# A change to a kernel

A Trainium2 kernel in Tile. Each change is traced through the code before it is run; then its result is given, and at the end why.

## The inputs

The reference program's inputs, by name, type and shape:

~~~text
x: float32 [8, 128, 64, 64]
L0_conv_off_w: float32 [27, 128, 3, 3]
L0_conv_off_b: float32 [27]
L0_conv_w: float32 [128, 128, 3, 3]
L0_conv_b: float32 [128]
L0_conv_gamma: float32 [128]
L0_conv_beta: float32 [128]
L1_conv_gate_w: float32 [4, 128]
L1_conv_gate_b: float32 [4]
L1_conv_gate_bias: float32 [4]
L1_conv_expert_w: float32 [4, 128, 128, 3, 3]
L1_conv_expert_b: float32 [4, 128]
L1_conv_shared_w: float32 [128, 128, 3, 3]
L1_conv_shared_b: float32 [128]
~~~

## The kernel

This version passes the check below. Parts that the changes do not touch are left out, as marked.

~~~python
from contextlib import ExitStack
import concourse.bass as bass
import concourse.tile as tile
from concourse import mybir
from concourse._compat import with_exitstack
from concourse.masks import make_identity
F32 = mybir.dt.float32
I32 = mybir.dt.int32
AF = mybir.ActivationFunctionType
ALU = mybir.AluOpType
AX = mybir.AxisListType
PSUM = bass.MemoryType.PSUM
DRAM = bass.MemoryType.DRAM
P = 128
H = W = 64
HW = H * W
HP = WP = H + 2
TAPS = 9
CH = 512
NCH = HW // CH
NE = 4
TOPK = 2
GN_EPS = 1e-5
BN_EPS = 1e-5
REACH = 2.0
SW = 8
NS = W // SW
NB = HW // NS // P
# ... lines 29 to 45 left out
NQ = HP * WP // P
TQ = 4
MARGIN = WP + 1
@with_exitstack
def deform_moe_conv(
# ... lines 51 to 62 left out
    expert_w: bass.AP,
    expert_b: bass.AP,
    shared_w: bass.AP,
# ... lines 66 to 70 left out
):
    nc = tc.nc
    B = x.shape[0]
    const = ctx.enter_context(tc.tile_pool(name="const", bufs=1))
    small = ctx.enter_context(tc.tile_pool(name="small", bufs=2))
    ydram = ctx.enter_context(tc.tile_pool(name="ydram", bufs=1, space=DRAM))
    gsel = const.tile([P, 32, 4], F32, name="gsel")
# ... lines 78 to 85 left out
    )
    gsel = gsel.rearrange("p a b -> p (a b)")
    nhalf = const.tile([P, 1], F32, name="nhalf")
    nc.gpsimd.memset(nhalf, -0.5)
    ident = const.tile([P, P], F32, name="ident")
    make_identity(nc, ident)
    db_sb = const.tile([P, 1], F32, name="db_sb")
    gamma_sb = const.tile([P, 1], F32, name="gamma_sb")
    beta_sb = const.tile([P, 1], F32, name="beta_sb")
    offb_sb = const.tile([P, 1], F32, name="offb_sb")
    lower = const.tile([P, NE, NE], F32, name="lower")
    nc.gpsimd.memset(lower, 1.0)
    nc.gpsimd.affine_select(
        out=lower, in_=lower, compare_op=ALU.is_gt, fill=0.0, base=0,
        pattern=[[1, NE], [-1, NE]], channel_multiplier=0,
    )
    gw_sb = const.tile([P, NE], F32, name="gw_sb")
    gb_sb = const.tile([P, NE], F32, name="gb_sb")
# ... lines 104 to 123 stand in the diff
        nc.vector.tensor_tensor(d, mv[:, 0:1], pm[:, 0:1], ALU.subtract)
        e = small.tile([P, 1], F32, name="e")
        nc.vector.scalar_tensor_tensor(e, d, d, mv[:, 1:2], ALU.mult, ALU.add)
        yield
        pv = ps.tile([P, CH], F32, name="pv", tag=tag)
        nc.tensor.matmul(pv[:, 0:1], lhsT=gsel, rhs=e, start=True, stop=True)
        gm = small.tile([P, 1], F32, name="gm")
        nc.vector.tensor_tensor(gm, mv[:, 0:1], d, ALU.subtract)
        scale = small.tile([P, 1], F32, name="scale")
        rsqrt(scale, pv[:, 0:1], GN_EPS)
        yield
        shift = small.tile([P, 1], F32, name="shift")
        nc.vector.scalar_tensor_tensor(shift, gm, -1.0, scale, ALU.mult, ALU.mult)
        pooled = small.tile([P, 1], F32, name="pooled")
        nc.vector.tensor_tensor(pooled, d, scale, ALU.mult)
        made.extend((scale, shift, pooled, gm))
    def idle(n):
        for _ in range(n):
            yield
    def padded(pool, name):
        t = pool.tile([P, HP, WP], F32, name=name)
        nc.vector.memset(t[:, 0, :], 0.0)
        nc.vector.memset(t[:, HP - 1, :], 0.0)
        nc.vector.memset(t[:, 1 : HP - 1, 0:1], 0.0)
        nc.vector.memset(t[:, 1 : HP - 1, WP - 1 : WP], 0.0)
        return t
    def by_windows():
        with ExitStack() as st:
            a1 = st.enter_context(tc.tile_pool(name="a1", bufs=1))
            a2 = st.enter_context(tc.tile_pool(name="a2", bufs=2))
            a3 = st.enter_context(tc.tile_pool(name="a3", bufs=3))
            a4 = st.enter_context(tc.tile_pool(name="a4", bufs=2))
            a5 = st.enter_context(tc.tile_pool(name="a5", bufs=2))
            a6 = st.enter_context(tc.tile_pool(name="a6", bufs=1))
            dram = st.enter_context(tc.tile_pool(name="dram", bufs=1, space=DRAM))
            ps_a = st.enter_context(tc.tile_pool(name="ps_a", bufs=2, space=PSUM))
            ps_o = st.enter_context(tc.tile_pool(name="ps_o", bufs=1, space=PSUM))
            ps_v = st.enter_context(tc.tile_pool(name="ps_v", bufs=3, space=PSUM))
            ps_y = st.enter_context(tc.tile_pool(name="ps_y", bufs=1, space=PSUM))
            st.enter_context(tc.manual_schedule())
            offw_sb = a6.tile([P, TAPS, 32], F32, name="offw_sb")
            dw_sb = a6.tile([P, TAPS, P], F32, name="dw_sb")
            base = a6.tile([P, 32], F32, name="base")
            grid = a6.tile([P, HAT], F32, name="grid")
            xs = a1.tile([P, HP, W], F32, name="xs")
            part = lambda c: xs[:, 1 + 8 * c : 9 + 8 * c, :].rearrange("p h w -> p (h w)")
            warm = const.tile([P, 1], F32, name="warm")
            nc.scalar.activation(warm, nhalf, AF.Sigmoid)
            for c in range(NCH):
# ... lines 173 to 207 left out
            def load(b, engine, n):
                for c in range(0, NCH, n):
                    engine.dma_start(
                        out=xs[:, 1 + 8 * c : 1 + 8 * (c + n), :].rearrange("p h w -> p (h w)"),
                        in_=x[b, :, c * CH : (c + n) * CH],
                    )
                    yield
            def positions(b, h):
                if h == 0:
                    made[b] = (
                        a2.tile([P, 2, NB, 4, 32], F32, name="om"),
                        a2.tile([P, NS, TAPS, NB], F32, name="msk"),
                    )
                return made[b]
            def transform(h, vt, *engines):
                e1, e2, e0, e3 = engines
                n = W // 4
                c0 = W // 2 * h
                even = lambda a, m: xs[:, :, c0 + a : c0 + a + 2 * m - 1 : 2]
                odd = lambda a, m: xs[:, :, c0 + a + 1 : c0 + a + 2 * m : 2]
                e1.tensor_tensor(vt[:, 1], even(0, n), odd(0, n), ALU.add)
                e2.tensor_tensor(vt[:, 2], odd(0, n), even(0, n), ALU.subtract)
                yield
                if h == 0:
                    e0.tensor_tensor(
                        vt[:, 0, :, 1:], odd(0, n - 1), odd(2, n - 1), ALU.subtract
                    )
                    e0.tensor_scalar(vt[:, 0, :, 0:1], odd(0, 1), -1.0, None, ALU.mult)
                    e3.tensor_tensor(vt[:, 3], even(0, n), even(2, n), ALU.subtract)
                else:
                    e0.tensor_tensor(vt[:, 0], odd(-2, n), odd(0, n), ALU.subtract)
                    e3.tensor_tensor(
                        vt[:, 3, :, : n - 1], even(0, n - 1), even(2, n - 1), ALU.subtract
                    )
                    e0.tensor_copy(vt[:, 3, :, n - 1 : n], even(2 * n - 2, 1))
# ... lines 243 to 256 left out
            def offsets(pc):
                half = a1.tile([P, H, SW // 2], F32, name="ohalf")
# ... lines 259 to 271 left out
            def turn(oc):
                po = ps_a.tile([P, NB, 4, 32], F32, name="po", tag="aux")
# ... lines 274 to 279 left out
            def reaches(b, h, flat):
                nc.vector.tensor_reduce(
                    reach[:, 2 * b + h : 2 * b + h + 1], flat[:, :, 0:18], AX.XY, ALU.max,
                    apply_absolute_value=True,
                )
            def place(b, h, flat):
                nc.vector.tensor_tensor(
                    made[b][0][:, h].rearrange("p a b c -> p (a b) c"), flat,
                    base.unsqueeze(1).to_broadcast([P, 4 * NB, 32]), ALU.add,
                )
            def mask(b, h):
                om, msk = made[b]
# ... lines 292 to 295 left out
            def table(b, engine, ps, tag):
                v = tables[b % 2].rearrange("(x r) (y c) -> r x y c", r=2, c=P)
                pairs = HP // 2
                for j0 in range(0, pairs, 4):
                    n = min(4, pairs - j0)
                    px = ps.tile([P, 4, P], F32, name="px", tag=tag)
                    for i in range(n):
                        r = 2 * (j0 + i)
                        nc.tensor.transpose(
                            px[:, i, :],
                            xs[:, r : r + 2, :].rearrange("p h w -> p (h w)"), ident,
                        )
                    tq = a2.tile([P, 4, P], F32, name="tq", bufs=5)
                    nc.scalar.copy(tq[:, :n, :], px[:, :n, :])
                    for r in range(2):
                        engine.dma_start(
                            out=v[r, 3 : 3 + W, 1 + j0 : 1 + j0 + n, :],
                            in_=tq[r * W : (r + 1) * W, :n, :],
                        )
                    yield
                tabled.add(b)
            def prepare(b):
                pace = 1 if b == 1 else 2
                stats = small.tile([P, NCH, 6], F32, name="stats")
                for c in range(NCH):
                    nc.vector.bn_stats(stats[:, c, :], part(c))
# ... lines 322 to 328 stand in the diff
                for c in range(NCH):
                    nc.scalar.activation(
                        part(c), part(c), AF.Identity, bias=shift, scale=scale
                    )
                    yield
                def half(h):
                    positions(b, h)
                    vt = a1.tile([P, 4, HP, W // 4], F32, name="vt")
                    yield from transform(h, vt, nc.vector, nc.gpsimd, nc.vector, nc.gpsimd)
                    if h == 1 and b + 1 < B:
                        loading.append(later(b + 1))
                    yield from idle(3)
                    got = []
                    for _ in convolve(vt, got):
                        yield from idle(pace)
                    for oc in offsets(*got):
                        yield
                    yield from idle(3)
                    flat = turn(oc)
                    reaches(b, h, flat)
                    place(b, h, flat)
                    yield
                    mask(b, h)
                    yield
                yield from half(0)
                yield from idle(2)
                for _ in table(b, nc.gpsimd, ps_a, "aux"):
                    yield from idle(pace)
                yield from half(1)
            def later(b):
                yield from idle(6)
                yield from load(b, nc.gpsimd, 2)
            def begin(coming):
                stats = small.tile([P, NCH, 6], F32, name="stats")
# ... lines 363 to 369 stand in the diff
                        nc.scalar.activation(
                            part(c), part(c), AF.Identity, bias=shift, scale=scale
                        )
                    else:
                        nc.vector.tensor_scalar(
                            part(c), part(c), scale, shift, ALU.mult, ALU.add
                        )
                positions(0, 0)
                tabling = table(0, nc.sync, ps_v, "pv")
                for _ in range(4):
                    next(tabling)
                vt = a1.tile([P, 4, HP, W // 4], F32, name="vt")
                run(transform(0, vt, nc.vector, nc.vector, nc.vector, nc.gpsimd))
                got = []
                for _ in convolve(vt, got):
                    for _ in range(2):
                        next(tabling, None)
                n = 4 * HP * W // 4
                vt = a5.tile([P, TAPS, CH], F32, name="val").rearrange("p k n -> p (k n)")
                vt = vt[:, :n].rearrange("p (k r t) -> p k r t", k=4, r=HP)
                run(transform(1, vt, nc.vector, nc.vector, nc.vector, nc.vector))
                run(load(1, nc.gpsimd, 2))
                wins[0] = windows(0)
                for oc in offsets(*got):
                    pass
# ... lines 395 to 398 left out
                next(hatting)
                mask(0, 0)
                for _ in range(2):
                    next(coming)
                run(hatting)
                smats[0] = matrix()
                room = a5.tile([P, TAPS, CH], F32, name="val").rearrange("p k n -> p (k n)")
# ... lines 406 to 408 left out
                room = a1.tile([P, 4, HP, W // 4], F32, name="vt")
                room = room.rearrange("p k r t -> p (k r t)")
                tps = [a3.tile([P, NSP], F32, name="tp") for _ in range(NQC - 1)]
# ... lines 412 to 418 left out
                got = []
# ... lines 420 to 449 left out
            def windows(i):
# ... lines 451 to 453 left out
                for h in range(2):
                    n = WIN // 2
                    src = bass.AP(
# ... lines 457 to 534 left out
            made = {}
# ... lines 536 to 553 left out
            def run(steps):
                for _ in steps:
                    pass
# ... lines 557 to 564 left out
            coming = rest()
# ... lines 566 to 594 left out
                            py = ps_y.tile([P, CH], F32, name="py")
# ... lines 596 to 609 left out
    def by_gathering():
        with ExitStack() as st:
            a1 = st.enter_context(tc.tile_pool(name="f1", bufs=1))
            a2 = st.enter_context(tc.tile_pool(name="f2", bufs=2))
# ... lines 614 to 617 left out
            ps_x = st.enter_context(tc.tile_pool(name="fx", bufs=1, space=PSUM))
            ps_t = st.enter_context(tc.tile_pool(name="ft", bufs=2, space=PSUM))
            ps_y = st.enter_context(tc.tile_pool(name="fy", bufs=2, space=PSUM))
            offw_sb = a1.tile([P, TAPS, 32], F32, name="foffw_sb")
            nc.sync.dma_start(out=offw_sb, in_=off_w)
            dw_sb = a1.tile([P, TAPS, P], F32, name="fdw_sb")
            nc.sync.dma_start(out=dw_sb, in_=dw)
            pad = padded(a1, "fpad")
            base = a1.tile([P, NT, 27], F32, name="fbase")
            gi = a1.tile([P, NT, 3, 3], I32, name="gi", tag="fl_i")
            bb = a1.tile([P, 27], F32, name="bb")
            nc.sync.dma_start(out=bb, in_=off_row.partition_broadcast(P))
            for half in range(2):
                rows = slice(64 * half, 64 * half + 64)
                nc.gpsimd.iota(
                    gi[rows], pattern=[[2, NT], [1, 3], [0, 3]], base=half - 1,
# ... lines 634 to 636 left out
            gj = a1.tile([P, NT, 3, 3], I32, name="gj", tag="fl_i")
            for half in range(2):
                rows = slice(64 * half, 64 * half + 64)
                nc.gpsimd.iota(
                    gj[rows], pattern=[[0, NT], [0, 3], [1, 3]], base=-1, channel_multiplier=1
# ... lines 642 to 644 left out
            nc.vector.tensor_tensor(
                base, base, bb.unsqueeze(1).to_broadcast([P, NT, 27]), ALU.add
            )
            table = dram.tile([MARGIN + HP * WP, 4 * P], F32, name="ftable")
            v = table.rearrange("r (s c) -> r s c", c=P)
            stat_d = dram.tile([B, P, NCH * 6], F32, name="stat_d")
            rest = HP * WP - NQ * P
            zeros = a1.tile([MARGIN, P], F32, name="fzeros")
            nc.gpsimd.memset(zeros, 0.0)
            for s in range(4):
                nc.sync.dma_start(out=v[:MARGIN, s, :], in_=zeros)
                r0 = MARGIN + NQ * P - s // 2 * WP - s % 2
                end = MARGIN + HP * WP
                nc.sync.dma_start(out=v[r0 : r0 + rest, s, :], in_=zeros[:rest])
                if r0 + rest < end:
                    nc.sync.dma_start(out=v[r0 + rest : end, s, :], in_=zeros[: end - r0 - rest])
            with tc.For_i(0, B, 1) as b:
                nc.sync.dma_start(
                    out=pad[:, 1 : H + 1, 1 : W + 1],
                    in_=x[bass.ds(b, 1)].rearrange("o c (h w) -> (o c) h w", w=W),
                )
                stats = small.tile([P, NCH, 6], F32, name="fstats")
# ... lines 667 to 673 stand in the diff
                    part = pad[:, 1 + 8 * c : 9 + 8 * c, 1 : W + 1]
                    nc.scalar.activation(part, part, AF.Identity, bias=shift, scale=scale)
                wts = a1.tile([P, NT, TAPS, 4], F32, name="wts")
                idx = a1.tile([P, NT, TAPS], I32, name="idx")
                for h in range(2):
                    po = ps_o.tile([P, TH, 32], F32, name="po")
                    for c in range(TH // TPC):
                        pc = ps_o.tile([32, CH], F32, name="pc")
                        r = 8 * (h * (TH // TPC) + c)
                        for k in range(TAPS):
                            ky, kx = divmod(k, 3)
                            nc.tensor.matmul(
                                pc,
                                lhsT=offw_sb[:, k, :],
                                rhs=pad[:, r + ky : r + ky + 8, kx : kx + W],
                                start=(k == 0),
                                stop=(k == TAPS - 1),
                            )
                        oc = a2.tile([32, CH], F32, name="oc", bufs=1)
# ... lines 693 to 698 left out
                    ts = slice(h * TH, (h + 1) * TH)
                    om = a1.tile([P, TH, 27], F32, name="fom")
                    nc.vector.tensor_tensor(om, po[:, :, 0:27], base[:, ts, :], ALU.add)
# ... lines 702 to 704 left out
                    nc.vector.tensor_scalar(pos, pos, -1.0, float(H), ALU.max, ALU.min)
                    fl_i = a1.tile([P, TH, 18], I32, name="fl_i")
                    nc.vector.tensor_copy(fl_i, pos)
                    fl = a1.tile([P, TH, 18], F32, name="fl")
                    nc.vector.tensor_copy(fl, fl_i)
                    up = a1.tile([P, TH, 18], F32, name="up")
                    nc.vector.tensor_tensor(up, fl, pos, ALU.is_gt)
                    nc.vector.tensor_tensor(fl, fl, up, ALU.subtract)
                    nc.vector.tensor_scalar(fl, fl, float(H - 1), None, ALU.min)
                    nc.vector.tensor_tensor(pos, pos, fl, ALU.subtract)
                    nc.vector.tensor_scalar(up, pos, -1.0, 1.0, ALU.mult, ALU.add)
                    lin = a1.tile([P, TH, TAPS], F32, name="lin")
                    nc.vector.scalar_tensor_tensor(
                        lin, fl[:, :, 0:9], float(WP), fl[:, :, 9:18], ALU.mult, ALU.add
                    )
                    nc.vector.tensor_scalar(
                        idx[:, ts, :], lin, float(MARGIN + WP + 1), None, ALU.add
# ... lines 722 to 734 left out
                for q in range(0, NQ, TQ):
                    n = min(TQ, NQ - q)
                    tq = a2.tile([P, TQ, P], F32, name="ftq")
                    px = ps_x.tile([P, 4, P], F32, name="px")
# ... lines 739 to 742 left out
                    for s in range(4):
                        r0 = MARGIN + q * P - s // 2 * WP - s % 2
# ... lines 745 to 749 left out
                for g in range(NCH):
                    py = ps_y.tile([P, CH], F32, name="py")
                    for k in range(TAPS):
                        pt = ps_t.tile([P, TPC, P], F32, name="pt")
                        for j in range(TPC):
# ... lines 755 to 765 left out
                            nc.scalar.activation(
                                acc, quad[:, 0:P], AF.Copy, scale=wts[:, t, k, 0:1]
                            )
                            for s in range(1, 4):
                                nc.vector.scalar_tensor_tensor(
                                    acc, quad[:, s * P : (s + 1) * P], wts[:, t, k, s : s + 1],
                                    acc, ALU.mult, ALU.add,
                                )
                            nc.tensor.transpose(pt[:, j, :], acc, ident)
                        val = ap4.tile([P, CH], F32, name="fval", bufs=2)
                        nc.scalar.copy(val, pt.rearrange("p j c -> p (j c)"))
                        nc.tensor.matmul(
                            py, lhsT=dw_sb[:, k, :], rhs=val, start=(k == 0),
                            stop=(k == TAPS - 1),
                        )
                    y = ap4.tile([P, NS, 8, SW], F32, name="fyt", bufs=2)
                    nc.scalar.activation(
                        y.rearrange("p s r c -> p r s c"),
                        py.rearrange("p (r s c) -> p r s c", r=8, s=NS),
                        AF.Identity, bias=db_sb,
                    )
                    nc.vector.bn_stats(yst[:, g, :], y.rearrange("p s r c -> p (s r c)"))
                    nc.sync.dma_start(
                        out=y_g[bass.ds(b, 1)].rearrange(
                            "o c (s r) -> (o c) s r", s=NS
                        )[:, :, 64 * g : 64 * g + 64],
                        in_=y.rearrange("p s r c -> p s (r c)"),
                    )
                nc.sync.dma_start(
                    out=stat_d[bass.ds(b, 1)].rearrange("o p n -> (o p) n"),
                    in_=yst.rearrange("p a b -> p (a b)"),
                )
            for b in range(B):
                nc.sync.dma_start(
                    out=ystats[:, b * NCH : (b + 1) * NCH, :].rearrange("p a b -> p (a b)"),
# ... lines 801 to 895 stand in the diff
                mine = biased.unsqueeze(2).to_broadcast([P, NE, NE])
# ... lines 897 to 905 stand in the diff
                wd = small.tile([P, NE], F32, name="wd")
                nc.vector.scalar_tensor_tensor(
                    wd, rank, TOPK - 0.5, score, ALU.is_lt, ALU.mult
                )
# ... lines 910 to 1022 stand in the diff
    with tc.If(is_far > 0):
        by_gathering()
        mixtures(y_g)
def kernel(**inputs):
    import numpy as _np
    import concourse.bacc as _bacc
    import concourse.tile as _tile
    from concourse import mybir as _mybir
    from concourse.bass_utils import run_bass_kernel_spmd as _run
    a = {k.replace("_conv_", "_"): _np.asarray(v) for k, v in inputs.items()}
    x = a["x"]
    batch, ch, hh, ww = x.shape
    rows = list(range(0, 18, 2)) + list(range(1, 18, 2)) + list(range(18, 27))
    taps = lambda w: w.reshape(w.shape[0], w.shape[1], 9)
    off_w = _np.zeros((ch, 9, 32), x.dtype)
    off_w[:, :, :27] = taps(a["L0_off_w"])[rows].transpose(1, 2, 0)
    off_b = _np.zeros((4, 32), x.dtype)
    off_b[:, :27] = a["L0_off_b"][rows]
    pix, tap = _np.arange(P)[:, None], _np.arange(9)[None, :]
    wbase = _np.zeros((P, 32), x.dtype)
    wbase[:, 0:9] = pix // SW % 2 + tap // 3 + 2
    wbase[:, 9:18] = pix % SW + tap % 3 + 2
    q = _np.arange(WR)
    wgrid = _np.concatenate([q % 4 * 2 + q // 4, _np.arange(WCX)]).astype(x.dtype)
    laid = [
# ... lines 1048 to 1050 left out
        ("dw", taps(a["L0_w"]).transpose(1, 2, 0)),
# ... lines 1052 to 1057 left out
        ("expert_w", a["L1_expert_w"].reshape(4, ch, ch, 9).transpose(2, 0, 3, 1)),
        ("expert_b", a["L1_expert_b"].T),
        ("shared_w", taps(a["L1_shared_w"]).transpose(1, 2, 0)),
        ("shared_b", a["L1_shared_b"].reshape(-1, 1)),
        ("off_row", a["L0_off_b"][rows].reshape(1, 27)),
# ... lines 1063 to 1084 left out
~~~

## The check

Each version is built for the chip and then run in the instruction-level simulator with its race detector on. The run must end, and the outputs must be finite and agree with the reference within bounds. A version can fail by a data race, a semaphore race, a deadlock, NaN or inf, wrong values, a read of memory that it has not written, or a refusal by the build. The simulator fills memory that was never written with NaN and refuses most reads of bytes that still belong to an earlier tile. Tile gives a tile its slot at its first write; tiles of one tag take their slots in the order in which the code first writes them, while other ready work may be reordered; a deadlock over slots is found when the kernel is built. The race detector takes semaphore waits and drains, with what follows from them, as order. Queue order serves between TensorE's matmuls and transposes, except in the row-tile case below; on another engine it does not order a compute instruction's write after an earlier compute instruction's read, whatever the distance. It also counts as data races, when nothing orders them, two engines on one PSUM bank and 32-partition quadrant, reads included; two matmuls from different row tiles of one tiling mode into one bank and quadrant; and two Pool instructions in which different Q7 cores both read or both write the same 16 partitions, the cores being counted from each operand's start partition. A wait on an engine's compute instruction covers its earlier compute instructions. Most reads of SBUF or PSUM bytes last written under another tensor's name are refused, padding included.

## Change 1, to the kernel above

~~~diff
--- before.py
+++ after.py
@@ -104,20 +104,16 @@
     gbias_sb = const.tile([P, NE], F32, name="gbias_sb")
     eb_sb = const.tile([P, NE], F32, name="eb_sb")
     sb_sb = const.tile([P, 1], F32, name="sb_sb")
-    border = const.tile([P, 2 * WP], F32, name="border")
-    nc.gpsimd.memset(border, 0.0)
     y_w = [ydram.tile([P, HW], F32, name=f"y_w{b}") for b in range(B)]
     y_g = ydram.tile([B, P, HW], F32, name="y_g")
     ystats = const.tile([P, B * NCH, 6], F32, name="ystats")
+    xmv = const.tile([P, B, 2], F32, name="xmv")
     reach = const.tile([P, B * 2], F32, name="reach")
     def rsqrt(dst, var, eps):
         ve = small.tile([P, 1], F32, name="ve")
         nc.vector.tensor_scalar(ve, var, eps, None, ALU.add)
         nc.gpsimd.tensor_tensor(dst, ve, nhalf, ALU.pow)
-    def group_affine(stats, ps, tag, made):
-        mv = small.tile([P, 2], F32, name="mv")
-        nc.vector.bn_aggr(mv, stats)
-        yield
+    def group_affine(mv, ps, tag, made):
         pm = ps.tile([P, CH], F32, name="pm", tag=tag)
         nc.tensor.matmul(pm[:, 0:1], lhsT=gsel, rhs=mv[:, 0:1], start=True, stop=True)
         d = small.tile([P, 1], F32, name="d")
@@ -322,7 +318,9 @@
                     yield
                 yield from idle(2 if b > 1 else 1)
                 affine = []
-                for _ in group_affine(stats, ps_a, "aux", affine):
+                nc.vector.bn_aggr(xmv[:, b, :], stats)
+                yield from idle(2)
+                for _ in group_affine(xmv[:, b, :], ps_a, "aux", affine):
                     yield from idle(2)
                 scale, shift = affine[:2]
                 yield
@@ -363,7 +361,8 @@
                 for c in range(NCH):
                     nc.vector.bn_stats(stats[:, c, :], part(c))
                 affine = []
-                run(group_affine(stats, ps_a, "aux", affine))
+                nc.vector.bn_aggr(xmv[:, 0, :], stats)
+                run(group_affine(xmv[:, 0, :], ps_a, "aux", affine))
                 scale, shift = affine[:2]
                 for c in range(NCH):
                     if c in (1, 4, 6):
@@ -667,7 +666,9 @@
                 for c in range(NCH):
                     nc.vector.bn_stats(stats[:, c, :], pad[:, 1 + 8 * c : 9 + 8 * c, 1 : W + 1])
                 affine = []
-                for _ in group_affine(stats, ps_x, "px", affine):
+                mv = small.tile([P, 2], F32, name="fmv")
+                nc.vector.bn_aggr(mv, stats)
+                for _ in group_affine(mv, ps_x, "px", affine):
                     pass
                 scale, shift = affine[:2]
                 for c in range(NCH):
@@ -801,95 +802,44 @@
                     in_=stat_d[b],
                 )
     def mixtures(ys):
-        ymv = const.tile([P, 2], F32, name="ymv")
-        nc.vector.bn_aggr(ymv, ystats)
-        yscale = const.tile([P, 1], F32, name="yscale")
-        rsqrt(yscale, ymv[:, 1:2], BN_EPS)
-        nc.vector.tensor_tensor(yscale, yscale, gamma_sb, ALU.mult)
-        yshift = const.tile([P, 1], F32, name="yshift")
-        nc.vector.tensor_tensor(yshift, ymv[:, 0:1], yscale, ALU.mult)
-        nc.vector.tensor_tensor(yshift, beta_sb, yshift, ALU.subtract)
         with ExitStack() as st:
-            b0 = st.enter_context(tc.tile_pool(name="b0", bufs=4))
+            b4 = st.enter_context(tc.tile_pool(name="b4", bufs=4))
             b1 = st.enter_context(tc.tile_pool(name="b1", bufs=1))
             b2 = st.enter_context(tc.tile_pool(name="b2", bufs=2))
             b3 = st.enter_context(tc.tile_pool(name="b3", bufs=3))
             ps_s = st.enter_context(tc.tile_pool(name="ps_s", bufs=2, space=PSUM))
-            ps_m = st.enter_context(tc.tile_pool(name="ps_m", bufs=3, space=PSUM))
-            sw_sb = b1.tile([P, TAPS, P], F32, name="sw_sb")
-            ew_sb = b1.tile([P, NE, TAPS, P], F32, name="ew_sb")
+            ps_m = st.enter_context(tc.tile_pool(name="ps_m", bufs=2, space=PSUM))
+            st.enter_context(tc.manual_schedule())
             QR = 16
-            RC = 8
+            NQ = H // QR
+            QN = QR * W
+            TW = W // 4
             VR = H // 2 + 2
+            ORDER = (1, 3, 2, 4, 0, 5)
+            def run(steps):
+                for _ in steps:
+                    pass
             def load(b, q):
-                yt = b0.tile([P, NS, QR * SW], F32, name="yt")
+                yt = b4.tile([P, NS, QR * SW], F32, name="yt")
                 nc.sync.dma_start(
                     out=yt,
                     in_=ys[b].rearrange("p (s n) -> p s n", s=NS)[
                         :, :, q * QR * SW : (q + 1) * QR * SW
                     ],
                 )
-                xt = b0.tile([P, QR, W], F32, name="xt")
-                nc.sync.dma_start(
-                    out=xt.rearrange("p h w -> p (h w)"),
-                    in_=x[b, :, q * QR * W : (q + 1) * QR * W],
-                )
-                return yt, xt
-            def residual(b, made):
-                add = nc.gpsimd if b else nc.vector
-                early = b > 1
-                stats = small.tile([P, NCH, 6], F32, name="stats")
-                x1 = b3.tile([P, HP, WP], F32, name="x1")
-                loads = [load(b, 0), load(b, 1)]
-                yield
-                for q in range(H // QR):
-                    yt, xt = loads[q]
-                    part = x1[:, 1 + q * QR : 1 + (q + 1) * QR, 1 : W + 1]
-                    nc.scalar.activation(
-                        part.rearrange("p r (s c) -> p r s c", c=SW),
-                        yt.rearrange("p s (r c) -> p r s c", c=SW),
-                        AF.Relu, bias=yshift, scale=yscale,
-                    )
-                    yield
-                    add.tensor_tensor(part, part, xt, ALU.add)
-                    if q + 2 < H // QR:
-                        loads.append(load(b, q + 2))
-                        if b == 0 and q == 1:
-                            nc.sync.dma_start(out=sw_sb, in_=shared_w)
-                            nc.sync.dma_start(out=ew_sb, in_=expert_w)
-                    yield
-                    for c in range(2):
-                        nc.vector.bn_stats(
-                            stats[:, 2 * q + c, :], part[:, c * RC : (c + 1) * RC, :]
-                        )
-                    yield from idle(2 if early else 1)
-                affine = []
-                for _ in group_affine(stats, ps_s, "pss", affine):
-                    yield from idle(3 if early else 1)
-                scale, _, pooled, gm = affine
-                yield from idle(2 if early else 0)
+                return yt.rearrange("p s (r c) -> p s r c", c=SW)
+            def quarter(x1, q):
+                return x1[:, q * QN : (q + 1) * QN]
+            def in_strips(part):
+                return part.rearrange("p (r s c) -> p s r c", s=NS, c=SW)
+            def gate(got):
                 pg = ps_s.tile([P, NE], F32, name="pg", tag="pss")
                 nc.tensor.matmul(
-                    pg, lhsT=pooled.to_broadcast([P, P]), rhs=gw_sb, start=True, stop=True
-                )
-                nc.scalar.activation(
-                    x1[:, 0 : HP : HP - 1, :], border.rearrange("p (a b) -> p a b", a=2),
-                    AF.Identity, bias=gm,
-                )
-                nc.scalar.activation(
-                    x1[:, 1 : HP - 1, 0 : WP : WP - 1],
-                    border[:, : 2 * H].rearrange("p (a b) -> p a b", b=2), AF.Identity, bias=gm,
-                )
-                gm2 = small.tile([P, 1], F32, name="gm2")
-                nc.vector.tensor_scalar(gm2, gm, -2.0, None, ALU.mult)
-                wmix = b2.tile([P, TAPS, P], F32, name="wmix")
-                nc.vector.tensor_scalar(wmix, sw_sb, scale, None, ALU.mult)
-                yield
+                    pg, lhsT=got["pooled"].to_broadcast([P, P]), rhs=gw_sb, start=True, stop=True
+                )
                 score = small.tile([P, NE], F32, name="score")
                 nc.vector.tensor_tensor(score, pg, gb_sb, ALU.add)
                 nc.scalar.activation(score, score, AF.Sigmoid)
-                v0 = b3.tile([P, 4, VR, W // 2], F32, name="v")
-                differences(x1, v0, 0)
                 yield
                 biased = small.tile([P, NE], F32, name="biased")
                 nc.vector.tensor_tensor(biased, score, gbias_sb, ALU.add)
@@ -897,9 +847,9 @@
                 others = biased.unsqueeze(1).to_broadcast([P, NE, NE])
                 ahead = small.tile([P, NE, NE], F32, name="ahead")
                 nc.vector.tensor_tensor(ahead, others, mine, ALU.is_equal)
-                nc.vector.tensor_tensor(ahead, ahead, lower, ALU.mult)
                 more = small.tile([P, NE, NE], F32, name="more")
                 nc.vector.tensor_tensor(more, others, mine, ALU.is_gt)
+                nc.vector.tensor_tensor(ahead, ahead, lower, ALU.mult)
                 nc.vector.tensor_tensor(ahead, ahead, more, ALU.add)
                 rank = small.tile([P, NE], F32, name="rank")
                 nc.vector.tensor_reduce(rank, ahead, AX.X, ALU.add)
@@ -910,113 +860,246 @@
                 tot = small.tile([P, 1], F32, name="tot")
                 nc.vector.tensor_reduce(tot, wd, AX.X, ALU.add)
                 nc.vector.reciprocal(tot, tot)
-                nc.vector.tensor_scalar(wd, wd, tot, None, ALU.mult)
+                got["wd"] = b3.tile([P, NE], F32, name="wds")
+                nc.vector.tensor_scalar(got["wd"], wd, tot, got["scale6"], ALU.mult, ALU.mult)
+                yield
                 mb = small.tile([P, NE], F32, name="mb")
                 nc.vector.tensor_tensor(mb, eb_sb, wd, ALU.mult)
-                bmix = small.tile([P, 1], F32, name="bmix")
-                nc.vector.tensor_reduce(bmix, mb, AX.X, ALU.add)
-                nc.vector.tensor_tensor(bmix, bmix, sb_sb, ALU.add)
-                nc.vector.tensor_scalar(wd, wd, scale, None, ALU.mult)
+                bsum = small.tile([P, 1], F32, name="bsum")
+                nc.vector.tensor_reduce(bsum, mb, AX.X, ALU.add)
+                got["bmix"] = b3.tile([P, 1], F32, name="bmix")
+                nc.vector.scalar_tensor_tensor(
+                    got["bmix"], bsum, tot, sb_sb, ALU.mult, ALU.add
+                )
+            def transform(got, h):
+                img = got["x1"][:, 31 * h * W : (31 * h + VR - 1) * W]
+                img = img.rearrange("p (r w) -> p r w", w=W)
+                v = b3.tile([P, 6, VR, TW], F32, name="v")
+                nc.gpsimd.memset(v[:, :, (VR - 1) * h, :], 0.0)
+                vi = v[:, :, 1 - h : VR - h, :]
+                d = b1.tile([P, VR - 1, W], F32, name="d")
+                nc.vector.tensor_tensor(
+                    d[:, :, 1 : W - 1], img[:, :, 2:W], img[:, :, 0 : W - 2], ALU.subtract
+                )
+                yield
+                a = b1.tile([P, VR - 1, TW, 2], F32, name="a")
+                x4 = img.rearrange("p r (t k) -> p r t k", k=4)
+                nc.vector.scalar_tensor_tensor(
+                    a, x4[:, :, :, 0:2], -4.0, x4[:, :, :, 2:4], ALU.mult, ALU.add
+                )
+                yield
+                d4 = d.rearrange("p r (t k) -> p r t k", k=4)
+                for k, c in ((3, 2.0), (4, -2.0)):
+                    nc.vector.scalar_tensor_tensor(
+                        vi[:, k], d4[:, :, :, 1], c, d4[:, :, :, 2], ALU.mult, ALU.add
+                    )
+                yield
+                gm = got["gm"]
+                nc.vector.tensor_scalar(d[:, :, 0:1], img[:, :, 1:2], gm, None, ALU.subtract)
+                nc.vector.tensor_scalar(
+                    d[:, :, W - 1 : W], img[:, :, W - 2 : W - 1], -1.0, gm, ALU.mult, ALU.add
+                )
+                nc.vector.scalar_tensor_tensor(
+                    vi[:, 0:6:5].rearrange("p k r t -> p r t k"),
+                    d4[:, :, :, 0:2], -4.0, d4[:, :, :, 2:4], ALU.mult, ALU.add,
+                )
+                yield
+                a1, a2 = a[:, :, :, 0], a[:, :, :, 1]
+                nc.vector.tensor_tensor(vi[:, 2], a2, a1, ALU.subtract)
+                nc.vector.scalar_tensor_tensor(vi[:, 1], a1, got["gm6"], a2, ALU.add, ALU.add)
+                got["v"].append(v)
+            def weigh(got):
+                taps = got["wmix"].rearrange("p (y x) o -> p x y o", x=3)
+                g0, g1, g2 = (taps[:, i] for i in range(3))
+                u = b2.tile([P, 4, 3, P], F32, name="u")
+                for k, c, f in ((0, 1.0, 1.0), (2, 0.25, 0.5)):
+                    e = b1.tile([P, 3, P], F32, name="e")
+                    nc.vector.scalar_tensor_tensor(e, g0, c, g2, ALU.mult, ALU.add)
+                    for i in range(2):
+                        nc.vector.scalar_tensor_tensor(
+                            u[:, k + i], g1, f - 2 * f * i, e, ALU.mult, ALU.add
+                        )
+                    yield
+                got["u"] = {0: g0, 5: g2, **{k: u[:, k - 1] for k in range(1, 5)}}
+            def affine(got, mv):
+                made = []
+                for _ in group_affine(mv, ps_s, "pss", made):
+                    yield
+                scale, _, got["pooled"], got["gm"] = made
+                for name, src, c in (("gm6", got["gm"], 6.0), ("scale6", scale, 1 / 6)):
+                    got[name] = b3.tile([P, 1], F32, name=name)
+                    nc.vector.tensor_scalar(got[name], src, c, None, ALU.mult)
+                got["wmix"] = b3.tile([P, TAPS, P], F32, name="wmix")
+                nc.scalar.activation(got["wmix"], sw_sb, AF.Copy, scale=got["scale6"])
+            def residual(b):
+                got = image[b]
+                x1 = got["x1"] = b3.tile([P, HW], F32, name="x1")
+                yts = [load(b, q) for q in range(NQ)]
+                yield
+                rsum = small.tile([P, NQ], F32, name="rsum")
+                for q in range(NQ):
+                    nc.scalar.activation(
+                        in_strips(quarter(x1, q)), yts[q], AF.Relu, bias=yshift, scale=yscale,
+                        accum_out=rsum[:, q : q + 1],
+                    )
+                    if q % 2:
+                        half = slice((q - 1) * QN, (q + 1) * QN)
+                        nc.gpsimd.dma_start(out=x1[:, half], in_=x[b, :, half], accum_op=ALU.add)
+                    yield
+                yield from idle(2)
+                mv = small.tile([P, 2], F32, name="mv")
+                ymean = small.tile([P, 1], F32, name="ymean")
+                nc.vector.tensor_reduce(ymean, rsum, AX.X, ALU.add)
+                nc.vector.scalar_tensor_tensor(
+                    mv[:, 0:1], ymean, 1.0 / HW, xmv[:, b, 0:1], ALU.mult, ALU.add
+                )
+                minus = small.tile([P, 1], F32, name="minus")
+                nc.vector.tensor_scalar(minus, mv[:, 0:1], -1.0, None, ALU.mult)
+                yield from idle(2)
+                squares = small.tile([P, NQ], F32, name="squares")
+                for q in range(NQ):
+                    junk = b1.tile([P, QN], F32, name="junk")
+                    nc.scalar.activation(
+                        junk, quarter(x1, q), AF.Square, bias=minus,
+                        accum_out=squares[:, q : q + 1],
+                    )
+                    yield
+                yield
+                var = small.tile([P, 1], F32, name="var")
+                nc.vector.tensor_reduce(var, squares, AX.X, ALU.add)
+                nc.vector.tensor_scalar(mv[:, 1:2], var, 1.0 / HW, None, ALU.mult)
+                yield
+                for _ in affine(got, mv):
+                    yield from idle(2)
+                yield from idle(2)
+                for _ in gate(got):
+                    yield
                 yield
                 for e in range(NE):
                     nc.vector.scalar_tensor_tensor(
-                        wmix, ew_sb[:, e], wd[:, e : e + 1], wmix, ALU.mult, ALU.add
-                    )
-                    yield
-                sums(x1, v0, 0, gm2)
-                yield
-                taps = wmix.rearrange("p (y x) o -> p y x o", x=3)
-                u = b2.tile([P, 3, 3, P], F32, name="u")
-                even = b2.tile([P, 3, P], F32, name="even")
-                nc.vector.tensor_tensor(even, taps[:, :, 0], taps[:, :, 2], ALU.add)
-                nc.vector.tensor_tensor(u[:, 0], even, taps[:, :, 1], ALU.add)
-                nc.vector.tensor_tensor(u[:, 1], even, taps[:, :, 1], ALU.subtract)
-                nc.vector.tensor_scalar(u[:, 2], taps[:, :, 2], -1.0, None, ALU.mult)
-                made[b] = (
-                    x1, v0, gm2, bmix,
-                    lambda k, ky: taps[:, ky, 0] if k == 0 else u[:, k - 1, ky],
-                )
-            def differences(x1, v, r0):
-                rows = slice(r0, r0 + VR)
-                nc.vector.tensor_tensor(
-                    v[:, 0 : 4 : 3].rearrange("p k r t -> p r t k"),
-                    x1[:, rows, 0:W].rearrange("p r (t k) -> p r t k", k=2),
-                    x1[:, rows, 2 : W + 2].rearrange("p r (t k) -> p r t k", k=2),
-                    ALU.subtract,
-                )
-            def sums(x1, v, r0, gm2):
-                rows = slice(r0, r0 + VR)
-                nc.vector.scalar_tensor_tensor(
-                    v[:, 1], x1[:, rows, 1 : W : 2], gm2, x1[:, rows, 2 : W + 1 : 2],
-                    ALU.add, ALU.add,
-                )
-                nc.vector.tensor_tensor(
-                    v[:, 2], x1[:, rows, 2 : W + 1 : 2], x1[:, rows, 1 : W : 2], ALU.subtract
-                )
-            def second(x1, gm2, halves):
-                v1 = b3.tile([P, 4, VR, W // 2], F32, name="v")
-                differences(x1, v1, H // 2)
-                yield
-                sums(x1, v1, H // 2, gm2)
-                halves.append(v1)
-            def output(b, q, pm, x1, bmix, last):
-                half = b2.tile([P, RC, W // 2], F32, name="half")
-                nc.scalar.activation(half, pm[:, 1], AF.Identity, bias=bmix, scale=0.5)
-                yield
-                ot = b2.tile([P, RC, W // 2, 2], F32, name="ot", bufs=4)
-                for i, c in enumerate((0.5, -0.5)):
+                        got["wmix"], ew_sb[:, e], got["wd"][:, e : e + 1], got["wmix"],
+                        ALU.mult, ALU.add,
+                    )
+                    yield
+                yield from weigh(got)
+                got["v"] = []
+                yield from transform(got, 0)
+            def output(b, q, pm, got):
+                e = b2.tile([P, 2, QR, TW], F32, name="e13")
+                nc.scalar.activation(e[:, 0], pm[:, 0], AF.Identity, bias=got["bmix"], scale=-1.0)
+                nc.scalar.activation(e[:, 1], pm[:, 1], AF.Copy, scale=-1.0)
+                yield
+                s = b2.tile([P, 2, QR, TW], F32, name="s")
+                nc.vector.tensor_tensor(s, e, pm[:, 2:4], ALU.subtract)
+                yield
+                d = b2.tile([P, 2, QR, TW], F32, name="ds")
+                nc.vector.tensor_tensor(d, e, pm[:, 2:4], ALU.add)
+                yield
+                ot = b3.tile([P, QR, TW, 4], F32, name="ot")
+                for i, r, c in ((2, s, -4.0), (1, d, -2.0), (0, s, -1.0), (3, d, -8.0)):
                     nc.vector.scalar_tensor_tensor(
-                        ot[:, :, :, i], pm[:, 2], c, half, ALU.mult, ALU.add
-                    )
-                yield
-                for i in range(2):
-                    nc.vector.tensor_tensor(ot[:, :, :, i], ot[:, :, :, i], pm[:, 3 * i], ALU.add)
-                yield
-                ot = ot.rearrange("p r t k -> p r (t k)")
+                        ot[:, :, :, i], r[:, 1], c, r[:, 0], ALU.mult, ALU.add
+                    )
+                    if i == 1:
+                        yield
+                for i, k, c in ((0, 4, 1.5), (3, 5, 6.0)):
+                    nc.vector.scalar_tensor_tensor(
+                        ot[:, :, :, i], pm[:, k], c, ot[:, :, :, i], ALU.mult, ALU.add
+                    )
+                yield
+                ot = ot.rearrange("p r t k -> p (r t k)")
+                last = b == B - 1 and q >= NQ - 2
                 (nc.vector if last else nc.gpsimd).tensor_tensor(
-                    ot, ot, x1[:, 1 + q * RC : 1 + (q + 1) * RC, 1 : W + 1], ALU.add
-                )
-                nc.sync.dma_start(
-                    out=out[b, :, q * RC * W : (q + 1) * RC * W],
-                    in_=ot.rearrange("p r w -> p (r w)"),
-                )
-            made = {}
-            coming = {0: residual(0, made), 1: residual(1, made)}
-            st.enter_context(tc.manual_schedule())
-            def run(steps):
-                for _ in steps:
-                    pass
-            run(coming.pop(0))
+                    ot, ot, quarter(got["x1"], q), ALU.add
+                )
+                nc.sync.dma_start(out=out[b, :, q * QN : (q + 1) * QN], in_=ot)
+            image = [{} for _ in range(B)]
+            got = image[0]
+            x1 = got["x1"] = b3.tile([P, HW], F32, name="x1")
+            yts = []
+            for q in range(NQ):
+                yts.append(load(0, q))
+                nc.sync.dma_start(out=quarter(x1, q), in_=x[0, :, q * QN : (q + 1) * QN])
+            sw_sb = b1.tile([P, TAPS, P], F32, name="sw_sb")
+            ew_sb = b1.tile([P, NE, TAPS, P], F32, name="ew_sb")
+            nc.sync.dma_start(out=sw_sb, in_=shared_w)
+            nc.sync.dma_start(out=ew_sb, in_=expert_w)
+            ymv = b1.tile([P, 2], F32, name="ymv")
+            nc.vector.bn_aggr(ymv, ystats)
+            yscale = b1.tile([P, 1], F32, name="yscale")
+            rsqrt(yscale, ymv[:, 1:2], BN_EPS)
+            nc.vector.tensor_tensor(yscale, yscale, gamma_sb, ALU.mult)
+            yshift = b1.tile([P, 1], F32, name="yshift")
+            nc.vector.tensor_tensor(yshift, ymv[:, 0:1], yscale, ALU.mult)
+            nc.vector.tensor_tensor(yshift, beta_sb, yshift, ALU.subtract)
+            for q in range(NQ):
+                nc.scalar.activation(yts[q], yts[q], AF.Relu, bias=yshift, scale=yscale)
+            for q in range(NQ):
+                part = in_strips(quarter(x1, q))
+                (nc.gpsimd if q > 1 else nc.vector).tensor_tensor(part, part, yts[q], ALU.add)
+            second = residual(1)
+            for _ in range(9):
+                next(second)
+            stats = small.tile([P, NCH, 6], F32, name="stats")
+            for c in range(NCH):
+                nc.vector.bn_stats(stats[:, c, :], x1[:, c * CH : (c + 1) * CH])
+            mv = small.tile([P, 2], F32, name="mv")
+            nc.vector.bn_aggr(mv, stats)
+            got["v"] = []
+            turning = transform(got, 0)
+            next(turning)
+            for _ in affine(got, mv):
+                next(turning)
+            gating = gate(got)
+            next(gating)
+            next(turning)
+            run(gating)
+            taps = got["wmix"].rearrange("p (y x) o -> p x y o", x=3)
+            for i in (0, 2, 1):
+                for e in range(NE):
+                    nc.vector.scalar_tensor_tensor(
+                        taps[:, i], ew_sb[:, e].rearrange("p (y x) o -> p x y o", x=3)[:, i],
+                        got["wd"][:, e : e + 1], taps[:, i], ALU.mult, ALU.add,
+                    )
+            run(turning)
+            run(weigh(got))
+            coming = {1: second}
             before = iter(())
             for b in range(B):
                 if b in coming:
                     run(coming.pop(b))
-                x1, v0, gm2, bmix, weight = made.pop(b)
-                halves = [v0]
-                late = second(x1, gm2, halves)
-                for q in range(H // RC):
-                    if q == 4:
+                got = image[b]
+                if b + 2 < B:
+                    coming[b + 2] = residual(b + 2)
+                late = transform(got, 1)
+                plan = [(q, k) for q in range(NQ) for k in ORDER]
+                if b == 0:
+                    early = [(q, k) for q in range(2) for k in (0, 5)]
+                    plan = early + [s for s in plan if s not in early]
+                pms, left = {}, {q: 6 for q in range(NQ)}
+                for n, (q, k) in enumerate(plan):
+                    if n == 11 or q == 2:
                         run(late)
-                        if b + 2 < B:
-                            coming[b + 2] = residual(b + 2, made)
-                    v = halves[q // 4]
-                    pm = ps_m.tile([P, 4, RC, W // 2], F32, name="pm")
-                    for k in (1, 2, 0, 3):
-                        for ky in range(3):
-                            r = RC * (q % 4) + ky
-                            nc.tensor.matmul(
-                                pm[:, k],
-                                lhsT=weight(k, ky),
-                                rhs=v[:, k, r : r + RC, :],
-                                start=(ky == 0),
-                                stop=(ky == 2),
-                            )
-                        next(before, None)
-                        for steps in coming.values():
-                            next(steps, None)
-                    if q in (0, 1):
+                    if q not in pms:
+                        pms[q] = ps_m.tile([P, 6, QR, TW], F32, name="pm")
+                    for ky in range(3):
+                        r = QR * (q % 2) + ky
+                        nc.tensor.matmul(
+                            pms[q][:, ORDER.index(k)],
+                            lhsT=got["u"][k][:, ky],
+                            rhs=got["v"][q // 2][:, k, r : r + QR, :],
+                            start=(ky == 0),
+                            stop=(ky == 2),
+                        )
+                    next(before, None)
+                    if n % 2:
                         next(late, None)
-                    before = output(b, q, pm, x1, bmix, b == B - 1 and q >= 6)
+                    for steps in coming.values():
+                        next(steps, None)
+                    left[q] -= 1
+                    if not left[q]:
+                        run(before)
+                        before = output(b, q, pms.pop(q), got)
             run(before)
     is_far = by_windows()
     mixtures(y_w)
~~~

### Trace

1. Hunks in order.
 - Constants: `border` goes; `xmv` [P, B, 2] is added; `group_affine` takes `mv` and loses one yield.
 - `prepare`, `begin` and gathering: each calls `bn_aggr` itself, into `xmv[:, b, :]`, `xmv[:, 0, :]` and `fmv`.
 - `mixtures`, pools: `b4`, `b1`, `b2`, `b3`; PSUM `ps_s` 2 buffers and `ps_m` 2 buffers of `pm` [P,6,16,16]; `manual_schedule` now covers everything.
 - `gate`, `transform`, `weigh`, `affine`, `residual`, `output`: six-point transform, DMA accumulate, accumulator outputs.
 - Main loop: 24 steps per image, advancing `before`, `late` and `coming`.

2. `xmv`. Does every image have its entry before `xmv[:, b, 0:1]` is read? `begin` writes image 0 and `prepare(b)` the others, from raw x, before the activation in place. `by_windows()` precedes both calls of `mixtures`. The residual reads it for b ≥ 1. Closed. The removed `border` was read only in the removed residual.

3. PSUM. `pm` is 6·16·16·4 = 6144 B, three banks; two buffers make six, `ps_s` two, so eight in all. Two k groups share a bank, but each runs ky = 0..2 before the next starts. The Trainium skill's PSUM page says that a starting matmul clears bits and not data, so a finished neighbour survives. For b=0 the early steps open q0 and q1; q2 opens at n=12, after `run(before)` at n=11 has issued all of output(0,0). Closed.

4. SBUF bytes per partition. `b3`: x1 49152, v 3·13056 = 39168, ot 12288, wmix 13824. `b4`: 16384. `b2`: u 12288, e13, s and ds 12288. `b1`: 4608 + 18432 + 8448 + 4224 + 1536 + 4096 = 41344. The sum is 196736 against about 208 KiB, leaving about 16 KB for small tiles and constants. No refusal shows here.

5. Arithmetic. With padded points P0..P5, `d[4t]` = P2−P0 and `d[4t+2]` = P4−P2, so k=0 is 4P0−5P2+P4; k=5 follows from odd indices. `a1` = −4P1+P3 and `a2` = −4P2+P4; their sum with `gm6` is k=1, their difference k=2. k=3 and 4 use ±2(P3−P1) + (P4−P2) with matching sign. The zeroed row stands for padding equal to `gm`. Weights carry 1/6: 1.5 restores 1/4 for k=0, 6.0 restores 1 for k=5. In `output`, s0 = −p1−p2+bias and s1 = −p3−p4, so factors −1 and −4 suit pixels 0 and 2; −2 and −8 suit d. Values agree. Rows 31..63 for h=1 end at 64·64, in bounds.

6. Operands. `nc.vector.tensor_tensor(s, e, pm[:, 2:4], ...)` has one PSUM input. Accumulate during DMA is issued from gpsimd, as the Trainium skill's DMA page requires. The Pool add takes `ot` and `x1`, both in SBUF. Closed.

7. Count the residual's steps, since `b1` has one buffer per tag. #1 loads; #2–5 quarters; #6–7 idle; #8–9 mean; #10–13 squares; #14 bare yield; #15 variance; #16–19 the two `group_affine` yields with `idle(2)`; #20–21 idle; #22–23 `gate`; #24 bare yield; #25–28 experts; #29–30 `weigh`; #31 is `transform` segment 1, #32 segment 2, #35 the end.

8. Image 1: nine steps before the loop, 24 in b=0, so #31 falls at b=0, n=21. `late` for b=0 runs at n = 1, 3, 5, 7, 9 and has finished. `run(coming.pop(1))` ends image 1's transform before b=1's `late` starts. Closed for b=0.

9. Image 2: `coming[2]` is made at b=0 before n=0, so 24 steps pass in b=0 and #25 is b=1, n=0. Thus #31 is b=1, n=6. Meanwhile `late = transform(got, 1)` for image 1 runs segment 1 at n=1 (first write of `d`), segment 2 at n=3 (`a`), segment 3 at n=5, segment 4 at n=7, segment 5 at n=9. Is the old `d` finished by n=6? No: segment 4 writes `d[:, :, 0:1]` and reads `d4` at n=7.

10. At n=6, `d = b1.tile([P, VR - 1, W], ...)` in image 2's segment 1 gets its first write on VectorE. The only slot belongs to image 1's `d`, whose last accesses come later on VectorE in the written order. The new write waits for the release, and the release waits for instructions behind it. `a` repeats the pattern: image 2's first write at n=7, image 1's last reads at n=9. Only reordering ready work within VectorE would escape, and `st.enter_context(tc.manual_schedule())` reads as fixing the order; its body is not printed.

11. Does another tag do the same? With B ≥ 4, image 3's `x1` takes image 0's slot. Its first ScalarE write is #2 at b=1, n=1. Image 0's last read is the Pool add of output(0,3), segment 6, at n=5. Between them, at n=2, `nc.gpsimd.dma_start(out=x1[:, half], ..., accum_op=ALU.add)` stands on Pool and waits for ScalarE. So Pool waits for ScalarE, which waits for a later Pool add: a second cycle in written order. The removed code made `residual(b + 2)` only at q == 4, after that output.

12. `v`, `u`, `wmix` and `gm`: v for image 2 at b=1, n=6 takes the slot of v(0, h=1), whose matmuls ended in b=0. u of image 2 at n=4 takes image 0's. `gm` of image 2 is written in b=0 after image 0's late read at n=7. These close.

13. Weighing. Data, PSUM banks and space close. The slot inversion on `d` needs B ≥ 3 and is independent of timing if the written engine order is kept; `x1` adds another for B ≥ 4. Slots are given at build, so the forecast is a deadlock found there. The remaining doubt is whether the builder may still move ready VectorE work ahead.

Verdict before the run: it deadlocks (chance of passing: 31 in 100).

### Result

The version deadlocked.

~~~text
DeadlockException: Deadlock detected!
Tile x1_9881 (needed by I-9901, InstActivation from kernel.py::941) is waiting for a slot of tag 'x1' (without tag= or offset=, a tile's tag is its name) of pool 'b3' (bufs=3); all of that tag's slots are held by x1_9406, x1_9441, x1_9567.
Tile d_9954 (needed by I-9955, InstTensorTensor from kernel.py::881) is waiting for a slot of tag 'd' (without tag= or offset=, a tile's tag is its name) of pool 'b1' (bufs=1); all of that tag's slots are held by d_9897.
If the tiles on a line above must be live at the same time, raise bufs= for their tag or give some of them another tag.
  line 1164, in kernel: with _tile.TileContext(nc) as tc:
~~~

## Trying a fix

Steps 10 and 11 found both cycles. `d_9954` is image 2's `d`, needing the one `b1` buffer that image 1's `d_9897` holds; `x1_9881` is image 3's, while the three `b3` buffers belong to images 0, 1 and 2. Starting `residual(b + 2)` later repairs both without more buffers.

~~~diff
--- before.py
+++ after.py
@@ -1070,6 +1070,4 @@
                     run(coming.pop(b))
                 got = image[b]
-                if b + 2 < B:
-                    coming[b + 2] = residual(b + 2)
                 late = transform(got, 1)
                 plan = [(q, k) for q in range(NQ) for k in ORDER]
@@ -1079,4 +1077,6 @@
                 pms, left = {}, {q: 6 for q in range(NQ)}
                 for n, (q, k) in enumerate(plan):
+                    if n == 6 and b + 2 < B:
+                        coming[b + 2] = residual(b + 2)
                     if n == 11 or q == 2:
                         run(late)
~~~

Starting at n=6 puts the first write of `x1` at n=7, after the add of the previous image's last output at n=5. Its `d` and `a` fall at n=12 and 13 of the next image, after `late` ended at n=9. All 35 steps fit in the remaining 18 plus 24. Buffers, tag orders and `gm` reuse at n=23 still close. The risk left is a fault of values or a race that the deadlock hid. Chance of passing: 85 in 100.

The patched version passed the check.

The run confirms that the later start clears both slot waits and that no fault shows behind them in the check; the patched version was not run on a chip. The patch cures the fault and keeps every buffer count. It starts image b + 2's steps six matmul steps later, at n=6, and the part left for the next image now ends at n=16 instead of n=10. The one move mends both tags, so neither was tested alone.

## Why change 1 failed

The deciding rule is Tile's: a tile gets its slot at its first write, and tiles of one tag are first written in written order. That write waits for the last use of the tile whose slot it takes, and here that use is queued behind the write itself for `d`, and behind a DMA that waits for the write for `x1`. Under `manual_schedule` the run showed no reordering that escapes it. Before the change, `residual(b + 2)` was made at q == 4, after the previous image's last output, and the removed transform wrote straight into `v`, with no one-buffer `d` or `a` shared between images.

On a chip. The build stops while the instructions are being ordered, so no program exists and nothing reaches a chip.

The trace in hindsight. The forecast was right. Steps 9 to 11 decided it, and they hold. Step 10 left open whether `manual_schedule`, whose body is not printed, keeps the written order; the result shows that no rescue by reordering came. The run also bears out step 11's condition of B ≥ 4. The `a` overlap of step 10 is not in the message; the patched version does not have it, since image 2's `a` moves to n=13, after `late`'s end at n=9.

To carry over. When a change starts a generator earlier under a manual schedule, or adds a tag that interleaved generators share, count for each tag the step of the new tile's first write against the last use of the tile whose slot it takes. Include what stands between them on each engine's queue, such as a DMA that waits for the new tile. A first write that comes before that use deadlocks where the use, or something that it needs, is queued behind the write or behind an instruction that waits for the write.
